# A change to a kernel

A Trainium2 kernel in Tile for eight cores. Each change is traced through the code before it is run; then its result is given, and at the end why.

## The inputs

From the reference program:

~~~python
kernel_name = 'mk_seq_postln_d1_jaxref_r8_f42381'
~~~

The reference program's inputs, by name, type and shape, before any split over the cores:

~~~text
L0_attn_hidden_states: bfloat16 [4, 512, 512]
L0_attn_wq: bfloat16 [512, 512]
L0_attn_bq: bfloat16 [512]
L0_attn_wk: bfloat16 [512, 512]
L0_attn_bk: bfloat16 [512]
L0_attn_wv: bfloat16 [512, 512]
L0_attn_bv: bfloat16 [512]
L0_attn_wl: bfloat16 [512, 512]
L0_attn_bl: bfloat16 [512]
L0_ffn_w1: bfloat16 [1376, 512]
L0_ffn_w2: bfloat16 [1376, 512]
L0_ffn_w3: bfloat16 [512, 1376]
~~~

## The kernel

This version passes the check below.

~~~python
import numpy as np
from concourse import mybir
from concourse.libnrt import PhysicalAddress, get_dma_mask_from_physical, logical_to_physical_core_id
from concourse.masks import make_identity
bf = mybir.dt.bfloat16
f32 = mybir.dt.float32
i16 = mybir.dt.int16
A = mybir.AluOpType
F = mybir.ActivationFunctionType
X = mybir.AxisListType.X
NF4 = np.array([-1.0, -0.6961928009986877, -0.5250730514526367, -0.39491748809814453,
                -0.28444138169288635, -0.18477343022823334, -0.09105003625154495, 0.0,
                0.07958029955625534, 0.16093020141124725, 0.24611230194568634,
                0.33791524171829224, 0.44070982933044434, 0.5626170039176941,
                0.7229568362236023, 1.0], dtype=np.float32)
BOUNDS = (NF4[:-1] + NF4[1:]) * np.float32(0.5)
KEY = 32767.0
GROUPS = [list(range(8))]
ACT_A = (3, 6, 9, 12)
ACT_B = (0, 2, 3, 5, 7, 9, 10, 12, 14)
def _bf16(v):
    u = np.array(v, np.float32).view(np.uint32)
    u = (u + 0x7FFF + ((u >> 16) & 1)) & 0xFFFF0000
    return float(u.astype(np.uint32).view(np.float32))
def _steps():
    out = [None] * 15
    at = 0.0
    for k in range(7, 15):
        d = _bf16(float(NF4[k + 1]) - at)
        at += d
        out[k] = (float(BOUNDS[k]) * KEY, A.is_gt, d)
    at = 0.0
    for k in range(6, -1, -1):
        d = _bf16(float(NF4[k]) - at)
        at += d
        out[k] = (float(BOUNDS[k]) * KEY, A.is_le, d)
    return out
def input_shard_spec():
    a = ("core_a", "core_b", "hbm")
    return {
        "L0_attn_hidden_states": (("core_a", "core_b"), "hbm", None),
        "L0_ffn_w1": (None, a),
        "L0_ffn_w2": (None, a),
        "L0_ffn_w3": (a, None),
    }
def kernel(tc, ins, outs):
    nc = tc.nc
    E = mybir.EngineType
    with tc.sbuf_pool(name="cst", bufs=1) as cst, tc.sbuf_pool(name="wk", bufs=2) as wk, \
            tc.sbuf_pool(name="stp", bufs=11) as stp, tc.psum_pool(name="pp", bufs=1) as pp, \
            tc.manual_schedule(engines={E.PE, E.Activation, E.DVE, E.Pool, E.SP}):
        _body(tc, ins, outs, cst, wk, stp, pp)
def _body(tc, ins, outs, cst, wk, stp, pp):
    nc = tc.nc
    E = mybir.EngineType
    V, S, P, T = nc.vector, nc.scalar, nc.gpsimd, nc.tensor
    x = ins["L0_attn_hidden_states"].rearrange("a s c -> (a s) c")
    w1, w2, w3 = ins["L0_ffn_w1"], ins["L0_ffn_w2"], ins["L0_ffn_w3"]
    out = outs[0].rearrange("a s c -> (a s) c")
    steps = _steps()
    def banks(b, n, name, dt=f32):
        return pp.tile([128, n, 512 if dt == f32 else 1024], dt, name=name, offset=2048 * b)
    warm = cst.tile([128, 512], bf, name="warm")
    V.memset(warm[:], 0.0)
    act0 = cst.tile([128, 1], f32, name="act0")
    wa = cst.tile([128, 2, 11, 64], bf, name="wa")
    for i, w in enumerate((w1, w2)):
        nc.sync.dma_start(out=wa[0:125, i, :, :], in_=w[0:1375, :].rearrange("(p t) c -> p t c", t=11))
        nc.scalar.dma_start(out=wa[125:128, i, :, :], in_=w[1375:1376, :].unsqueeze(0).broadcast_to([3, 11, 64]))
    S.activation(act0[:], warm[:, 0:1], F.Exp)
    xT = cst.tile([128, 4, 256], bf, name="xT")
    wqkvT = [cst.tile([128, 4, 512], bf, name=f"w{n}T") for n in "qkv"]
    nc.sync.dma_start_transpose(wqkvT[0][:], ins["L0_attn_wq"][:, :])
    nc.sync.dma_start_transpose(xT[:], x)
    nc.sync.dma_start_transpose(wqkvT[1][:], ins["L0_attn_wk"][:, :])
    nc.sync.dma_start_transpose(wqkvT[2][:], ins["L0_attn_wv"][:, :])
    wb = cst.tile([128, 26, 32], bf, name="wb")
    V.memset(wb[:], 0.0)
    w3f = w3.rearrange("d h -> (d h)").rearrange("(r f) -> r f", f=2752)
    wbf = wb[:].rearrange("p b c -> p (b c)")
    nc.sync.dma_start(out=wbf[0:32, 32:800], in_=w3f[:, 0:768])
    nc.sync.dma_start(out=wbf[32:64, 0:832], in_=w3f[:, 1344:2176])
    nc.sync.dma_start(out=wbf[64:96, 32:672], in_=w3f[:, 768:1408])
    nc.sync.dma_start(out=wbf[96:128, 0:640], in_=w3f[:, 2112:2752])
    xtok = cst.tile([128, 2, 512], bf, name="xtok")
    nc.sync.dma_start(out=xtok[:], in_=x.rearrange("(t p) c -> p t c", p=128))
    ident = cst.tile([128, 128], bf, name="ident")
    make_identity(nc, ident[:])
    bias = cst.tile([128, 3, 512], bf, name="bias")
    for i, n in enumerate("qkv"):
        src = ins[f"L0_attn_b{n}"].rearrange("(a n) -> a n", a=1)
        u = (0, 64, 0)[i]
        nc.gpsimd.dma_start(out=bias[u:u + 33:32, i, :], in_=src.broadcast_to([2, 512]))
    one0 = cst.tile([128, 128], bf, name="one0")
    V.memset(one0[:], 1.0)
    eps = cst.tile([128, 1], f32, name="eps")
    V.memset(eps[:], 1e-5)
    nhalf = cst.tile([128, 1], f32, name="nhalf")
    V.memset(nhalf[:], -0.5)
    thr = cst.tile([128, 15], f32, name="thr")
    scaled = {}
    for k in sorted(set(ACT_A) | set(ACT_B)):
        V.memset(thr[:, k:k + 1], -steps[k][0])
        scaled[k] = cst.tile([128, 128], bf, name=f"sc{k}")
        V.tensor_scalar(scaled[k][:], ident[:], abs(steps[k][2]) * 0.5, None, op0=A.mult)
    base = {name: sum(steps[k][2] * 0.5 for k in ks) for name, ks in (("a", ACT_A), ("b", ACT_B))}
    qd = cst.tile([128, 16, 32, 2], bf, name="qd")
    kd = []
    for t in range(2):
        z = cst.tile([128, 16, 32, 2], bf, name=f"kd{t}")
        P.memset(z[:, :, 16 - 16 * t:32 - 16 * t, :].rearrange("p a d b -> p a (d b)"), 0.0)
        kd.append(z)
    v2, v2z = [], []
    for t in range(2):
        z = cst.tile([128, 32, 18], bf, name=f"v2{t}")
        P.memset(z[:, :, 16:18], 1.0)
        v2.append(z)
        v2z.append(cst.tile([128, 32, 4, 18], bf, name=f"v2z{t}"))
    P.memset(v2z[0][:].rearrange("p j c d -> p (j c d)").bitcast(f32), 0.0)
    class Dequant:
        def __init__(self, name, keyf, width, act, matmuls, pool):
            self.name, self.keyf, self.width, self.mm, self.pool = name, keyf, width, matmuls, pool
            self.dve = [k for k in range(15) if k not in act]
            self.act = list(act)
            self.left = 15
            self.n = 0
            self.todo = []
        def _acc(self, src, eye):
            self.mm(src, eye, self.n == 0, self.n == self.left - 1)
            self.n += 1
        def step(self, n=1):
            for _ in range(n):
                k = self.dve.pop(0)
                th, op, d = steps[k]
                src = self.pool.tile([128, self.width], bf, name="step" + self.name)
                V.tensor_scalar(src[:], self.keyf, th, d, op0=op, op1=A.mult)
                self.todo.append((src, ident))
        def sign(self):
            k = self.act.pop(0)
            src = self.pool.tile([128, self.width], bf, name="step" + self.name)
            S.activation(src[:], self.keyf, F.Sign, bias=thr[:, k:k + 1])
            self.todo.append((src, scaled[k]))
        def sum(self, n=1):
            for _ in range(n):
                self._acc(*self.todo.pop(0))
    W12 = cst.tile([128, 8, 1376], bf, name="W12")
    W3T = cst.tile([128, 8, 11, 64], bf, name="W3T")
    every = [cst.tile([128, 8, n], bf, name=f"every{i}") for i, n in enumerate((512, 256, 256, 256, 256))]
    ama = cst.tile([128, 12, 2], bf, name="ama")
    V.memset(ama[:, 11, :], 0.0)
    keya = cst.tile([128, 11, 2, 64], i16, name="keya")
    rca = cst.tile([128, 11, 2], f32, name="rca")
    for w in range(2):
        V.tensor_reduce(ama[:, 0:11, w], wa[:, w], axis=X, op=A.max, apply_absolute_value=True)
    V.tensor_scalar(rca[:], ama[:, 0:11, :], 1.2e-38, None, op0=A.max)
    V.reciprocal(rca[:], rca[:])
    rck = cst.tile([128, 11], f32, name="rck")
    V.tensor_scalar(rck[:], rca[:, :, 1], KEY, None, op0=A.mult)
    P.tensor_tensor(out=keya[:, 0:7, 1, :], in0=wa[:, 1, 0:7], in1=rck[:, 0:7].unsqueeze(2).broadcast_to([128, 7, 64]),
                    op=A.mult)
    for w, t0 in ((0, 0), (1, 7)):
        V.scalar_tensor_tensor(keya[:, t0:11, w, :], wa[:, w, t0:11], KEY,
                               rca[:, t0:11, w].unsqueeze(2).broadcast_to([128, 11 - t0, 64]), op0=A.mult, op1=A.mult)
    xTp = cst.tile([128, 4, 2, 4, 32], bf, name="xTp")
    for n in range(4):
        P.tensor_copy(xTp[:, n], xT[:, n, :].rearrange("p (t j c) -> p t c j", t=2, c=4))
    P.memset(v2z[1][:].rearrange("p j c d -> p (j c d)").bitcast(f32), 0.0)
    for i, e in enumerate(every):
        p = slice(0, 128) if i == 0 else slice(64 * ((i - 1) % 2), 64 * ((i - 1) % 2) + 64)
        P.memset(e[p, 1:8, :].rearrange("p r f -> p (r f)").bitcast(f32), 0.0)
    D = [banks(i, 1, f"Da{i}")[:, 0] for i in range(4)]
    def mm_a(src, eye, start, stop):
        for j in range(4):
            n = 384 if j < 3 else 256
            for i in range(4):
                p = slice(32 * i, 32 * i + 32)
                T.matmul(D[i][32 * j:32 * j + 32, 0:n], lhsT=eye[p, p], rhs=src[p, 384 * j:384 * j + n],
                         start=start, stop=stop)
    x1s, x1T = [None, None], cst.tile([128, 2, 8, 128], bf, name="x1T")
    def scale_of(st, act=False):
        mv = wk.tile([128, 2], f32, name="mv")
        V.bn_aggr(mv[:], st[:])
        if act:
            rs = wk.tile([128, 1], f32, name="rs")
            S.activation(rs[:], mv[:, 1:2], F.Sqrt, bias=eps[:])
            V.reciprocal(rs[:], rs[:])
            return mv, rs
        ve = wk.tile([128, 1], f32, name="ve")
        V.tensor_scalar(ve[:], mv[:, 1:2], 1e-5, None, op0=A.add)
        rs = wk.tile([128, 1], f32, name="rs")
        P.tensor_tensor(out=rs[:], in0=ve[:], in1=nhalf[:], op=A.pow)
        return mv, rs
    def layernorm(r, o):
        st = wk.tile([128, 6], f32, name="st")
        V.bn_stats(st[:], r)
        mv, rs = scale_of(st)
        return lambda: V.tensor_scalar(o, r, mv[:, 0:1], rs[:], op0=A.subtract, op1=A.mult)
    qT = cst.tile([128, 32, 32], bf, name="qT")
    kz = cst.tile([128, 2, 32, 32], bf, name="kz")
    def turn(dst, src):
        V.transpose(dst.rearrange("p j h -> p (j h)").bitcast(f32).rearrange("p (j a) -> p a j", a=16),
                    src[:].rearrange("p a d b -> p (a d b)").bitcast(f32).rearrange("p (a d) -> p a d", a=16))
    def proj_bias(jobs):
        for ps, n, u in jobs:
            T.matmul(ps, lhsT=one0[u:u + 1, :], rhs=bias[u:u + 1, n, :], start=True, stop=False)
    def proj(ps, n, t):
        for c in range(4):
            l = xT[:, c, 128 * t:128 * t + 128] if n < 2 else xTp[:, c, t].rearrange("p c j -> p (c j)")
            T.matmul(ps, lhsT=l, rhs=wqkvT[n][:, c, :], start=False, stop=(c == 3))
    def evict_qk(ps, z, t):
        S.copy(z[:, :, 16 * t:16 * t + 16, :].rearrange("p a d b -> p a b d"),
               ps.rearrange("p (a b d) -> p a b d", a=16, b=2))
    def evict_v(ps, t):
        vt = wk.tile([128, 512], bf, name="vt")
        S.copy(vt[:], ps)
        return vt
    def turn_v(vt, t):
        V.transpose(v2[t][:].rearrange("p j d -> p (j d)").bitcast(f32).rearrange("p (j d) -> p d j", d=9)[:, 0:8, :],
                    vt[:].bitcast(f32).rearrange("p (t d) -> p d t", d=8))
    def spread_v(t):
        for c in range(4):
            cs = slice(32 * c, 32 * c + 32)
            P.tensor_copy(v2z[t][cs, :, c, :].bitcast(f32), v2[t][cs, :, :].bitcast(f32))
    def scores(sc):
        for m in range(8):
            for c in range(4):
                for g in range(4):
                    gs = slice(32 * g, 32 * g + 32)
                    o = sc[g][32 * c:32 * c + 32].rearrange("p (t m s) -> p t m s", t=2, m=8)
                    T.matmul(o[:, :, m, :], lhsT=qT[gs, 4 * m + c, :],
                             rhs=kz[gs, :, 4 * m + c, :], start=(m == 0), stop=False, skip_group_check=True)
    class Attention:
        def __init__(self, t, sc):
            self.t = t
            self.pr = wk.tile([128, 16, 32, 2], bf, name="pr")
            self.mx = [wk.tile([128, 8], bf, name=f"mx{g}") for g in range(4)]
            self.sv = [sc[g][:, 256 * t:256 * t + 256].rearrange("p (m s) -> p m s", s=32) for g in range(4)]
        def rowmax(self, gs=range(4)):
            for g in gs:
                V.tensor_reduce(self.mx[g][:], self.sv[g], axis=X, op=A.max, negate=True)
        def submax(self, gs=range(4)):
            for g in gs:
                T.matmul(self.sv[g], lhsT=ident[:], rhs=self.mx[g][:].unsqueeze(2).broadcast_to([128, 8, 32]),
                         start=False, stop=True, skip_group_check=True)
        def exp(self, gs=range(4)):
            for g in gs:
                S.activation(self.pr[:, 4 * g:4 * g + 4].rearrange("p a s b -> p a b s"),
                             self.sv[g].rearrange("p (a b) s -> p a b s", b=2), F.Exp, scale=0.25)
        def turn_p(self):
            self.pT = wk.tile([128, 16, 32, 2], bf, name="pT")
            V.transpose(self.pT[:].rearrange("p a t b -> p (a t b)").bitcast(f32),
                        self.pr[:].rearrange("p a t b -> p (a t b)").bitcast(f32))
        def context(self, most, last):
            self.cx = ((0, 28, most), (28, 32, last))
            for m in range(8):
                for g in range(4):
                    j = 8 * g + m
                    o = most[:, 72 * m:72 * m + 72] if m < 7 else last
                    T.matmul(o[32 * g:32 * g + 32, :], lhsT=self.pT[:, j // 2, :, j % 2],
                             rhs=v2z[self.t][:, j, :, :].rearrange("p c d -> p (c d)"),
                             start=(m in (0, 7)), stop=True, skip_group_check=True)
        def normalize(self):
            rc = wk.tile([128, 32], f32, name="rcs")
            cn = wk.tile([128, 32, 16], bf, name="cn")
            cv = [(slice(a, b), c.rearrange("p (m d) -> p m d", d=18)) for a, b, c in self.cx]
            for k, c in cv:
                V.reciprocal(rc[:, k], c[:, :, 16])
            for k, c in cv:
                V.tensor_tensor(out=cn[:, k], in0=c[:, :, 0:16],
                                in1=rc[:, k].unsqueeze(2).broadcast_to([128, k.stop - k.start, 16]), op=A.mult)
            self.ct = wk.tile([128, 512], bf, name="ct")
            V.transpose(self.ct[:].bitcast(f32).rearrange("p (h d) -> p d h", d=8),
                        cn[:].rearrange("p m d -> p (m d)").bitcast(f32).rearrange("p (j d) -> p d j", d=8))
        def residual(self, b):
            t = self.t
            self.r = banks(b, 1, f"res{t}")[:, 0]
            T.matmul(self.r, lhsT=ident[:], rhs=xtok[:, t, :], start=True, stop=False)
            T.matmul(self.r, lhsT=ident[:], rhs=self.ct[:], start=False, stop=True)
        def norm(self):
            x1s[self.t] = cst.tile([128, 512], bf, name=f"x1{self.t}")
            self.fin = layernorm(self.r, x1s[self.t][:])
        def turn_x(self):
            t = self.t
            for i, copy in enumerate((S.copy, V.tensor_copy)):
                pt = banks(i, 1, f"ptx{t}{i}", bf)[:, 0, 0:512].rearrange("p (q k) -> p q k", q=4)
                for q in range(4):
                    for u in range(2):
                        c = 64 * (4 * i + q)
                        T.transpose(pt[64 * u:64 * u + 64, q, :], x1s[t][:, c:c + 64], ident[:])
                copy(x1T[:, t, 4 * i:4 * i + 4], pt)
    hTs = [cst.tile([128, 11, 128], bf, name=f"hT{t}") for t in range(2)]
    HT = ((0, 4), (4, 8), (8, 11))
    def up_mm(t, n, b):
        h0, h1 = HT[n]
        gu = banks(b, 2, f"gu{t}{n}")
        def part(h):
            m = 128 if h < 10 else 96
            cols = slice(128 * (h - h0), 128 * (h - h0) + 128)
            for q in range(8):
                for u in range(2):
                    us = slice(64 * u, 64 * u + 64)
                    T.matmul(gu[0:m, u, cols], lhsT=W12[us, q, 128 * h:128 * h + m], rhs=x1T[us, t, q, :],
                             start=(q == 0), stop=(q == 7))
        return gu, part
    def up_all(t, n, b):
        gu, part = up_mm(t, n, b)
        for h in range(*HT[n]):
            part(h)
        return gu
    def up_act(t, n, gu):
        h0, h1 = HT[n]
        for a, b2, m in ((h0, h1, 128),) if h1 < 11 else ((h0, 10, 128), (10, 11, 96)):
            cs = slice(128 * (a - h0), 128 * (b2 - h0))
            sg = wk.tile([128, 512], bf, name="sg")
            S.activation(sg[0:m, cs], gu[0:m, 0, cs], F.Silu)
            V.tensor_tensor(out=hTs[t][0:m, a:b2, :].rearrange("p h k -> p (h k)"), in0=sg[0:m, cs],
                            in1=gu[0:m, 1, cs], op=A.mult)
    def down(t, bs):
        n = 512 // len(bs)
        y = [cst.tile([128, n], bf, name=f"y{t}{i}") for i in range(len(bs))]
        st = wk.tile([128, len(bs), 6], f32, name=f"st{t}")
        po = []
        for i, b in enumerate(bs):
            c = slice(n * i, n * i + n)
            po.append(banks(b, 1, f"po{t}{i}")[:, 0, 0:n])
            T.matmul(po[i], lhsT=ident[:], rhs=x1s[t][:, c], start=True, stop=False)
            for h in range(11):
                m = 128 if h < 10 else 96
                rhs = W3T[0:m, 8 * i // len(bs):8 * (i + 1) // len(bs), h, :]
                T.matmul(po[i], lhsT=hTs[t][0:m, h, :], rhs=rhs, start=False, stop=(h == 10))
            V.bn_stats(st[:, i, :], po[i])
        mv, rs = scale_of(st, act=t == 1)
        for i in range(len(bs)):
            V.tensor_scalar(y[i][:], po[i], mv[:, 0:1], rs[:], op0=A.subtract, op1=A.mult)
        return y
    qa = Dequant("a", keya[:].rearrange("p t w c -> p (t w c)"), 1408, ACT_A, mm_a, stp)
    warmup = banks(7, 1, "warmup")[:, 0]
    for _ in range(48):
        T.matmul(warmup[:, 0:144], lhsT=warm[:, 0:128], rhs=warm[:, 0:144], start=True, stop=True)
    ps = [banks(4 + i, 1, f"qk{i}")[:, 0] for i in range(4)]
    proj_bias([(ps[i], i // 2, 32 * i) for i in range(4)])
    for j in range(4):
        for i in range(4):
            p = slice(32 * i, 32 * i + 32)
            T.matmul(D[i][32 * j:32 * j + 32, 384:390], lhsT=ident[p, p],
                     rhs=ama[p, 3 * j:3 * j + 3, :].rearrange("p t w -> p (t w)"), start=True, stop=True)
            if j == 3:
                T.matmul(D[i][96:128, 256:384], lhsT=warm[p, 0:32], rhs=warm[p, 0:128], start=True, stop=True)
    amx = cst.tile([128, 4, 6], bf, name="amx")
    for i in range(4):
        S.copy(amx[:, i, :], D[i][:, 384:390])
    qa.step(2)
    qa.sign()
    qa.step(4)
    proj(ps[0], 0, 0)
    proj(ps[1], 0, 1)
    evict_qk(ps[0], qd, 0)
    evict_qk(ps[1], qd, 1)
    qa.sum(3)
    qa.sign()
    turn(qT[:], qd)
    qa.step(2)
    proj(ps[2], 1, 0)
    qa.sum(4)
    proj(ps[3], 1, 1)
    evict_qk(ps[2], kd[0], 0)
    turn(kz[:, 0], kd[0])
    qa.step(1)
    halves = cst.tile([128, 26], bf, name="halves")
    V.tensor_reduce(halves[:], wb[:], axis=X, op=A.max, apply_absolute_value=True)
    amb = cst.tile([128, 26], bf, name="amb")
    V.memset(amb[:], 0.0)
    for i in range(4):
        p = slice(32 * i, 32 * i + 32)
        o, n = (1, 12) if i % 2 == 0 else (0, 13)
        hv = halves[p, o:o + 2 * n].rearrange("p (k j) -> p k j", j=2)
        V.tensor_tensor(out=amb[p, o:o + 2 * n].rearrange("p (k j) -> p k j", j=2),
                        in0=hv[:, :, 0].unsqueeze(2).broadcast_to([32, n, 2]),
                        in1=hv[:, :, 1].unsqueeze(2).broadcast_to([32, n, 2]), op=A.max)
    rcb = cst.tile([128, 26], f32, name="rcb")
    V.tensor_scalar(rcb[:], amb[:], 1.2e-38, None, op0=A.max)
    V.reciprocal(rcb[:], rcb[:])
    wbn = cst.tile([128, 26, 32], f32, name="wbn")
    P.tensor_tensor(out=wbn[:], in0=wb[:], in1=rcb[:].unsqueeze(2).broadcast_to([128, 26, 32]), op=A.mult)
    qa.sign()
    evict_qk(ps[3], kd[1], 1)
    qa.sign()
    pv = [banks(4 + t, 1, f"v{t}")[:, 0] for t in range(2)]
    proj_bias([(pv[0], 2, 0), (pv[1], 2, 32)])
    vt = []
    for t in range(2):
        proj(pv[t], 2, t)
        vt.append(evict_v(pv[t], t))
    qa.sum(2)
    turn(kz[:, 1], kd[1])
    qa.step(2)
    sc = [banks(4 + g, 1, f"sc{g}")[:, 0] for g in range(4)]
    scores(sc)
    a0, a1 = Attention(0, sc), Attention(1, sc)
    turn_v(vt[0], 0)
    spread_v(0)
    keyb = cst.tile([128, 26, 32], i16, name="keyb")
    S.activation(keyb[:].rearrange("p b c -> p (b c)"), wbn[:].rearrange("p b c -> p (b c)"), F.Copy, scale=KEY)
    a0.rowmax()
    qa.sum(6)
    WIN = [(0, n) for n in range(6)] + [(1, n) for n in range(5)]
    def mm_b(src, eye, start, stop):
        for n in range(6):
            for a in range(2):
                if (a, n) in WIN:
                    p = slice(64 * a, 64 * a + 64)
                    T.matmul(D3[:, a, 64 * n:64 * n + 64], lhsT=src[p, 32 + 128 * n:160 + 128 * n],
                             rhs=eye[p, p], start=start and n == 0, stop=stop, skip_group_check=True)
    qb = Dequant("b", keyb[:].rearrange("p b c -> p (b c)"), 832, ACT_B, mm_b, stp)
    qb.sign()
    a0.submax()
    a0.exp()
    with tc.collective(replica_groups=GROUPS, shared_outs=[W12[:], W3T[:]] + [e[:] for e in every], sems=8) as cc:
        def broadcast(dst, src, n):
            inc = cc.remote_dma_broadcast_einops(dst, src, remote_sem=cc.sems[n], repeat="R p f -> S p R f")
            return lambda: cc.wait_inc(cc.sems[n], inc, acquire=[dst])
        def to_first(jobs):
            for arm in tc.SwitchCoreId([E.Pool]):
                r = arm.logical % 8
                phys = [logical_to_physical_core_id(arm.logical - r + k, arm.node_id_4, trn_type="TRN2") for k in range(8)]
                mask = [get_dma_mask_from_physical(p, phys[0]) for p in phys]
                pa = PhysicalAddress.from_phys(phys[0], node_id=arm.node_id_4)
                for e, p, y in jobs:
                    if r:
                        cc.remote_dma(every[e][p, r, :], y[p, :], remote_sem=cc.sems[3 + e], pid=pa.pnc,
                                      routing_id=pa.rid, dma_engine_mask=mask[r])
                    else:
                        cc.wait_inc(cc.sems[3 + e], sum(bin(m).count("1") for m in mask[1:]), acquire=[every[e][p, :, :]])
        m12 = cst.tile([128, 1408], bf, name="m12")
        dq = cst.tile([128, 4, 3, 128], bf, name="dq")
        def scale_a(i):
            V.scalar_tensor_tensor(dq[:, i].rearrange("p t (w c) -> p (t w) c", w=2),
                                   D[i][:, 0:384].rearrange("p (b c) -> p b c", c=64), base["a"],
                                   amx[:, i, :].unsqueeze(2).broadcast_to([128, 6, 64]), op0=A.add, op1=A.mult)
        def gather_a(e):
            pt = (zero[:, 0:384].bitcast(bf) if e == 0 else banks(2, 1, "pta1", bf)[:, 0, 0:768]).rearrange("p (i j t q) -> p i t j q", i=2, j=4, t=3)
            for i in range(2):
                for t in range(3):
                    T.transpose(pt[:, i, t], dq[:, 2 * e + i, t, :], ident[:])
            S.copy(m12[:, 704 * e:704 * e + 704].rearrange("p (i q u) -> p i u q", i=2, u=11),
                   pt.rearrange("p i t j q -> p i j t q").rearrange("p i j t q -> p i (j t) q")[:, :, 0:11, :])
            n = 704 if e == 0 else 672
            return broadcast(W12[:, :, 704 * e:704 * e + n], m12[:, 704 * e:704 * e + n], e)
        scale_a(0)
        scale_a(1)
        zero = banks(0, 1, "zero")[:, 0]
        g = [gather_a(0)]
        qb.sign()
        scale_a(2)
        a0.turn_p()
        a0.context(banks(1, 1, "cx0")[:, 0, 0:504], zero[:, 440:512])
        scale_a(3)
        a0.normalize()
        g.append(gather_a(1))
        amrb = cst.tile([128, 26, 32], bf, name="amrb")
        P.tensor_copy(amrb[:], amb[:].unsqueeze(2).broadcast_to([128, 26, 32]))
        for w in g:
            w()
        a1.rowmax((0, 1))
        D3 = banks(2, 2, "Db")
        qb.sign()
        qb.sign()
        a0.residual(1)
        a1.submax((0, 1))
        qb.sum(3)
        spin = banks(0, 1, "spin")[:, 0]
        T.matmul(spin, lhsT=warm[:, 0:128], rhs=warm[:], start=True, stop=True)
        a1.exp((0, 1))
        a0.norm()
        qb.sign()
        a1.rowmax((2, 3))
        a1.submax((2, 3))
        a1.exp((2, 3))
        qb.sum(1)
        a0.fin()
        a0.turn_x()
        a1.turn_p()
        turn_v(vt[1], 1)
        spread_v(1)
        qb.sign()
        qb.step(6)
        g00, up = up_mm(0, 0, 4)
        up(0)
        qb.sum(2)
        up(1)
        qb.sum(3)
        a1.context(sc[2][:, 0:504], sc[3][:, 0:72])
        qb.sign()
        qb.sign()
        qb.sign()
        pmb = banks(0, 2, "pmb", bf)
        amTb = cst.tile([128, 11, 64], bf, name="amTb")
        amv = amrb[:].rearrange("p b c -> p (b c)")
        for n in range(6):
            for a in range(2):
                if (a, n) in WIN:
                    p = slice(64 * a, 64 * a + 64)
                    T.transpose(pmb[:, a, 64 * n:64 * n + 64], amv[p, 32 + 128 * n:160 + 128 * n], ident[p, p])
        for a, (k0, k1) in enumerate(((0, 6), (6, 11))):
            S.copy(amTb[:, k0:k1, :].rearrange("p k d -> p (k d)"), pmb[:, a, 0:64 * (k1 - k0)])
        a1.normalize()
        qb.sum(6)
        a1.residual(0)
        up(2)
        m3 = cst.tile([128, 11, 64], bf, name="m3")
        for a, (k0, k1) in enumerate(((0, 6), (6, 11))):
            for q in range(2):
                V.scalar_tensor_tensor(m3[:, k0:k1, q::2],
                                       D3[:, a, 0:64 * (k1 - k0)].rearrange("p (k b r) -> p b k r", b=2, r=32)[:, q], base["b"],
                                       amTb[:, k0:k1, 32 * q:32 * q + 32], op0=A.add, op1=A.mult)
        broadcast(W3T[:].rearrange("p r t d -> p r (t d)"), m3[:].rearrange("p t d -> p (t d)"), 2)()
        a1.norm()
        a1.fin()
        up(3)
        up_act(0, 0, g00)
        u1 = up_all(0, 1, 6)
        up_act(0, 1, u1)
        a1.turn_x()
        u2 = up_all(0, 2, 4)
        up_act(0, 2, u2)
        u0 = up_all(1, 0, 0)
        (y0,) = down(0, (2,))
        up_act(1, 0, u0)
        to_first([(0, slice(0, 128), y0)])
        u1 = up_all(1, 1, 6)
        up_act(1, 1, u1)
        u2 = up_all(1, 2, 4)
        up_act(1, 2, u2)
        S.activation(act0[:], eps[:], F.Sqrt)
        y1 = down(1, (3, 2))
        to_first([(1 + i, slice(64 * (i % 2), 64 * (i % 2) + 64), y1[i // 2]) for i in range(4)])
    ov = out.rearrange("(r t p) c -> p r t c", p=128, t=2)
    nc.sync.dma_start(out=ov[:, 0, 0, :], in_=y0[:])
    nc.sync.dma_start(out=ov[:, 1:8, 0, :], in_=every[0][:, 1:8, :])
    for i in range(2):
        nc.scalar.dma_start(out=ov[:, 0, 1, 256 * i:256 * i + 256], in_=y1[i][:])
    for i in range(4):
        p = slice(64 * (i % 2), 64 * (i % 2) + 64)
        c = slice(256 * (i // 2), 256 * (i // 2) + 256)
        nc.sync.dma_start(out=ov[p, 1:8, 1, c], in_=every[1 + i][p, 1:8, :])
~~~

## The check

Each version is built for the chip and then run in the instruction-level simulator with its race detector on. The run must end, and the outputs must be finite and agree with the reference within bounds. A version can fail by a data race, a semaphore race, a deadlock, NaN or inf, wrong values, a read of memory that it has not written, or a refusal by the build. The simulator fills memory that was never written with NaN and refuses most reads of bytes that still belong to an earlier tile. Tile gives a tile its slot at its first write; tiles of one tag take their slots in the order in which the code first writes them, while other ready work may be reordered; a deadlock over slots is found when the kernel is built.

## Change 1, to the kernel above

~~~diff
--- before.py
+++ after.py
@@ -279,10 +279,10 @@
         def norm(self):
             x1s[self.t] = cst.tile([128, 512], bf, name=f"x1{self.t}")
             self.fin = layernorm(self.r, x1s[self.t][:])
-        def turn_x(self):
+        def turn_x(self, b=0):
             t = self.t
             for i, copy in enumerate((S.copy, V.tensor_copy)):
-                pt = banks(i, 1, f"ptx{t}{i}", bf)[:, 0, 0:512].rearrange("p (q k) -> p q k", q=4)
+                pt = banks(b + i, 1, f"ptx{t}{i}", bf)[:, 0, 0:512].rearrange("p (q k) -> p q k", q=4)
                 for q in range(4):
                     for u in range(2):
                         c = 64 * (4 * i + q)
@@ -467,46 +467,52 @@
         qb.sign()
         a0.residual(1)
         a1.submax((0, 1))
+        pmb = banks(0, 1, "pmb", bf)[:, 0]
+        amv = amrb[:].rearrange("p b c -> p (b c)")
+        for a in range(2):
+            p = slice(64 * a, 64 * a + 64)
+            for n in range(6 - a):
+                T.transpose(pmb[:, 384 * a + 64 * n:384 * a + 64 * n + 64], amv[p, 32 + 128 * n:160 + 128 * n], ident[p, p])
+            T.transpose(pmb[:, 896:1024], warm[:, 0:128], ident[:])
+        amTb = cst.tile([128, 11, 64], bf, name="amTb")
         qb.sum(3)
-        spin = banks(0, 1, "spin")[:, 0]
-        T.matmul(spin, lhsT=warm[:, 0:128], rhs=warm[:], start=True, stop=True)
         a1.exp((0, 1))
         a0.norm()
-        qb.sign()
+        S.copy(amTb[:].rearrange("p k d -> p (k d)"), pmb[:, 0:704])
         a1.rowmax((2, 3))
         a1.submax((2, 3))
         a1.exp((2, 3))
         qb.sum(1)
         a0.fin()
+        turn_v(vt[1], 1)
+        spread_v(1)
+        qb.step(2)
         a0.turn_x()
         a1.turn_p()
-        turn_v(vt[1], 1)
-        spread_v(1)
-        qb.sign()
-        qb.step(6)
+        qb.sign()
+        qb.sign()
+        qb.step(4)
         g00, up = up_mm(0, 0, 4)
         up(0)
+        up(1)
+        a1.context(sc[2][:, 0:504], sc[3][:, 0:72])
+        up(2)
+        up(3)
+        qb.sign()
+        qb.sign()
+        qb.sign()
         qb.sum(2)
-        up(1)
-        qb.sum(3)
-        a1.context(sc[2][:, 0:504], sc[3][:, 0:72])
-        qb.sign()
-        qb.sign()
-        qb.sign()
-        pmb = banks(0, 2, "pmb", bf)
-        amTb = cst.tile([128, 11, 64], bf, name="amTb")
-        amv = amrb[:].rearrange("p b c -> p (b c)")
-        for n in range(6):
-            for a in range(2):
-                if (a, n) in WIN:
-                    p = slice(64 * a, 64 * a + 64)
-                    T.transpose(pmb[:, a, 64 * n:64 * n + 64], amv[p, 32 + 128 * n:160 + 128 * n], ident[p, p])
-        for a, (k0, k1) in enumerate(((0, 6), (6, 11))):
-            S.copy(amTb[:, k0:k1, :].rearrange("p k d -> p (k d)"), pmb[:, a, 0:64 * (k1 - k0)])
         a1.normalize()
-        qb.sum(6)
-        a1.residual(0)
-        up(2)
+        g01, up = up_mm(0, 1, 0)
+        up(4)
+        up(5)
+        a1.residual(6)
+        up(6)
+        up(7)
+        qb.sum(9)
+        a1.norm()
+        up_act(0, 0, g00)
+        a1.fin()
         m3 = cst.tile([128, 11, 64], bf, name="m3")
         for a, (k0, k1) in enumerate(((0, 6), (6, 11))):
             for q in range(2):
@@ -514,15 +520,10 @@
                                        D3[:, a, 0:64 * (k1 - k0)].rearrange("p (k b r) -> p b k r", b=2, r=32)[:, q], base["b"],
                                        amTb[:, k0:k1, 32 * q:32 * q + 32], op0=A.add, op1=A.mult)
         broadcast(W3T[:].rearrange("p r t d -> p r (t d)"), m3[:].rearrange("p t d -> p (t d)"), 2)()
-        a1.norm()
-        a1.fin()
-        up(3)
-        up_act(0, 0, g00)
-        u1 = up_all(0, 1, 6)
-        up_act(0, 1, u1)
-        a1.turn_x()
+        up_act(0, 1, g01)
         u2 = up_all(0, 2, 4)
         up_act(0, 2, u2)
+        a1.turn_x(6)
         u0 = up_all(1, 0, 0)
         (y0,) = down(0, (2,))
         up_act(1, 0, u0)
~~~

### Trace

1. The hunks, in order.
   - `turn_x(self, b=0)`: the tile `ptx{t}{i}` moves from bank `i` to bank `b + i`.
   - After `a1.submax((0, 1))`: `pmb` becomes one bf16 bank at offset 0 (1024 columns), with eleven 64-column transposes and two 128-column transposes of `warm`. `amTb` is created here.
   - `spin` (bank 0) is removed, one `qb.sign()` is removed, and the `amTb` copy takes the place of that sign.
   - `turn_v`, `spread_v(1)` and `qb.step(2)` go before `a0.turn_x()`. Two signs and `step(4)` come after `a1.turn_p()`.
   - `up(0..3)` (banks 4, 5) surround `a1.context`. `g01` (banks 0, 1) is built with `up(4..7)`, and `a1.residual` moves to bank 6.
   - `qb.sum(9)`, `a1.norm()`, `up_act(0, 0, g00)` and `a1.fin()` now precede `m3`.
   - After the broadcast: `up_act(0, 1, g01)`, `u2`, and then `a1.turn_x(6)`.

2. Layout of the new `pmb`. For a=0, n=0..5 the outputs are columns 0:64 to 320:384. For a=1, n=0..4 they are 384:448 to 640:704. The filler takes 896:1024, whose last byte is 2047, so it stays in one bank. `S.copy(amTb..., pmb[:, 0:704])` therefore gives k=0..5 from a=0 and k=6..10 from a=1, at 64k. The old code placed k 0..5 from `pmb[:, 0, 0:384]` and 6..10 from `pmb[:, 1, 0:320]`, so the mapping is the same. All 704 columns on 128 partitions are written, since each input is 64 partitions by 128 columns. The input `amv` is bf16, and so are `warm` and the output, as a transpose needs.

3. Do the transposes use unlike row tiles in one bank? For a=0 the operands sit on partitions 0:64 and for a=1 on 64:128. The old form gave each `a` its own bank; now both write bank 0. The Trainium skill's PSUM page warns that different row tiles may not access one bank at the same time, and that queue order alone does not keep them apart. This is the serious suspicion.

4. The test of it is the line `T.transpose(pmb[:, 896:1024], warm[:, 0:128], ident[:])`, inside the `a` loop but after the `n` loop. The order on the array is six transposes on rows 0:64, one on rows 0:128, five on rows 64:128, one on rows 0:128. The full-height one shares rows 0:64 with what precedes it and rows 64:128 with what follows. The concurrency that the TensorE page describes is between instructions on disjoint row groups, and matmuls start and complete in program order. No two neighbours here have disjoint rows, and 128 streamed columns stand between the two halves. The passing kernel also puts a short-row write and a full-row write next to each other in one bank: `proj_bias` with K=1, then `proj` with K=128 into the same `ps`. The suspicion closes on the filler, with some residue as to how the detector models it.

5. Who owns bank 0 before `pmb`? `zero` holds the e=0 transposes and the last context block. Its last reader is `a0.normalize()`, issued earlier. `pmb` is last read by the `amTb` copy, which precedes `a0.turn_x()` in the code, so `ptx00` can take bank 0. `gu01` takes banks 0 and 1 after the two `turn_x` copies. In bank 1 the chain is `cx0`, `res0` (last read by `a0.fin()`), `ptx01`, `gu01`. Finally `u0 = up_all(1, 0, 0)` follows `up_act(0, 1, g01)`. No old tile is touched after its successor's first write.

6. Banks 4 to 7. `gu00` takes banks 4 and 5; `sc[0]` and `sc[1]` are last read by `a1.exp((0, 1))`, earlier. `a1.context(sc[2]..., sc[3]...)` still owns 6 and 7, and `a1.normalize()` reads both. `a1.residual(6)` comes after that normalize and needs its `ct` anyway. `a1.turn_x(6)` puts `ptx10` on bank 6 after `a1.fin()` read `res1`, and `ptx11` on bank 7 after `sc[3]`. `up_all(0, 2, 4)` follows `up_act(0, 0, g00)`, and `up_all(1, 1, 6)` follows the `ptx` copies. The old `residual(0)` would have met `gu01` in bank 0; the new argument avoids that.

7. The count of the second dequantization. Signs: 1 before the collective, 1 after `gather_a(0)`, 2, 2, 3, making 9 = len(ACT_B). Steps: 2 + 4 = 6. Sums: 3 + 1 + 2 + 9 = 15, so `start` falls on the first and `stop` on the fifteenth. At each sum the list is long enough: 4 made before `sum(3)`, 1 left for `sum(1)`, 11 queued before `sum(2)`, then 9.

8. Can eleven queued tiles block with `bufs=11`? Instances 5 to 15 are outstanding together, exactly 11. Instance 12 needs the slot of instance 1 and instance 15 that of instance 4. Instances 1 to 4 are consumed by `sum(3)` and `sum(1)`, which stand earlier on TensorE and need only tiles made earlier. There is no twelfth outstanding tile.

9. Wait cycles between engines. TensorE at `pmb` needs `amrb`, which Pool writes before `for w in g: w()`. ScalarE's `amTb` copy needs only those transposes. TensorE's `a0.turn_x` needs `a0.fin()`, earlier on VectorE; its copies precede the two new signs on ScalarE and `turn_p` on VectorE. `a1.context` needs `pT` and `v2z[1]`, both produced by earlier code. `sum(9)` needs steps and signs already issued. `up_act(0, 0, g00)` needs `up(0..3)`, complete before `sum(2)`. Each dependency points back in code order, so no cycle forms.

10. The split up-projection. `up` is rebound by `g01, up = up_mm(0, 1, 0)` after `up(3)`, and HT[1] is (4, 8), so `up(4)` writes columns 0:128 and `up(7)` 384:512. Row half u always goes to bank b+u, and each column group runs q=0..7 before the next starts in that bank. `a1.residual(6)` between `up(5)` and `up(6)` touches only bank 6. W12 was acquired by `w()`, and `x1T[:, 0]` is written by `a0.turn_x()`.

11. Rotating `wk` tiles. `mv`, `rs` and `ve` have two slots; token tile 0 and token tile 1 use one each, and a0's are finished at `a0.fin()`. The third `mv`, in `down(0, ...)`, comes after both `fin` calls. `sg` inside `up_act(0, 0, g00)` has another tag than what `a1.fin()` later reads. `pT`, `cn` and `ct` keep two instances each.

12. The removed `spin` has no reader. The W3T broadcast keeps its source `m3`, its semaphore 2 and its acquire; `down` still reads W3T after it. `a1.norm()`'s Pool `pow` now precedes the wait, which removes a delay and adds no dependency. `x1s[1]` is written before `a1.turn_x(6)`, and `x1T[:, 1]` before `up_all(1, 0, 0)`.

13. Weighing. Slots, bank lifetimes, counts and layouts all close. The riskiest new access is the pair of row tiles in bank 0 for `pmb`; the full-height `T.transpose(pmb[:, 896:1024], warm[:, 0:128], ident[:])` between them closes it. A bank conflict there is the leading alternative. The forecast is that the version passes.

Verdict before the run: it passes the check (chance of passing: 86 in 100).

### Result

The version failed with a data race.

~~~text
concourse.bass_interp.WorkerRaceCondition: Worker process crashed during simulation: 2 (exit code 1), 3 (exit code 1), 5 (exit code 1), 7 (exit code 1), 8 (exit code 1)
Worker 2 raised bass_rust.PsumBankConflict: PSUM bank conflict (core 1): PE WRITE(pmb_886) and the earlier PE WRITE(pmb_886) both use PSUM bank 0, partitions 0-31, and nothing orders them: the earlier instruction is PE instruction #1048 and engine PE is only synchronized with PE instructions through #1028. PSUM collision: two Tensor Engine matmuls from different row tiles (stationary operands at SBUF partitions 0 and 64, tiling mode 64x128) write the same PSUM bank quadrant (partitions 0-127 and 0-127) without ordering. The PE array runs different row tiles of one tiling mode concurrently; on  [cut]
Prior Instruction I-892 :  PE Matmult out=[dt.bfloat16@pmb_886_set+320:[[1024, 128], [1, 64]]] in=[dt.bfloat16@ident_133_set:[[128, 64], [1, 64]], dt.bfloat16@amrb_870_set+672:[[832, 64], [1, 128]]] start_tensor_calc=True stop_tensor_calc=True is_transpose=True tile_size=(64, 128) tile_position=(0, 0) ldweights=False  layer=timed_kernel
Current Instruction I-894 :  PE Matmult out=[dt.bfloat16@pmb_886_set+384:[[1024, 128], [1, 64]]] in=[dt.bfloat16@ident_133_set+8256:[[128, 64], [1, 64]], dt.bfloat16@amrb_870_set+53280:[[832, 64], [1, 128]]] start_tensor_calc=True stop_tensor_calc=True is_transpose=True tile_size=(64, 128) tile_position=(64, 0) ldweights=False  layer=timed_kernel
Prior Instruction Traceback:
File "kernel.py", line 52, in kernel
_body(tc, ins, outs, cst, wk, stp, pp)
File "kernel.py", line 475, in _body
T.transpose(pmb[:, 384 * a + 64 * n:384 * a + 64 * n + 64], amv[p, 32 + 128 * n:160 + 128 * n], ident[p, p])
~~~

## Trying a fix

Step 3 raised this hazard and step 4 wrongly closed it. The prior I-892 is a=0, n=5: `pmb` column 320, `amrb` offset 32+640=672, tile position (0, 0). The current I-894 is a=1, n=0: column 384, offset 64*832+32=53280, position (64, 0). Both are 64x128 tiles writing bank 0. The earlier instruction is PE #1048, while the synchronization reaches only #1028; the filler transpose of `warm` between the halves supplies queue order, which the check does not accept. The change set this off by folding the two banks of `pmb` into one. Banks 1 and 4 to 7 are occupied here, and `D3` takes 2 and 3 at `qb.sum(3)`, so a second bank would delay the early transposes or those sums. A repair must remove the row tiles: one 128-row transpose per window yields both halves. The other printed row-tile pairs keep separate banks.

~~~diff
--- before.py
+++ after.py
@@ -470,9 +470,7 @@
         pmb = banks(0, 1, "pmb", bf)[:, 0]
         amv = amrb[:].rearrange("p b c -> p (b c)")
-        for a in range(2):
-            p = slice(64 * a, 64 * a + 64)
-            for n in range(6 - a):
-                T.transpose(pmb[:, 384 * a + 64 * n:384 * a + 64 * n + 64], amv[p, 32 + 128 * n:160 + 128 * n], ident[p, p])
-            T.transpose(pmb[:, 896:1024], warm[:, 0:128], ident[:])
+        pmv = pmb[:, 0:768].rearrange("p (a n d) -> p a n d", a=2, n=6)
+        for n in range(6):
+            T.transpose(pmv[:, :, n, :], amv[:, 32 + 128 * n:160 + 128 * n], ident[:])
         amTb = cst.tile([128, 11, 64], bf, name="amTb")
         qb.sum(3)
~~~

Every `pmb` transpose now uses all 128 rows, so no two row tiles meet in bank 0. Input partition 64a+d lands at column 384a+64n+d, exactly where the copy of columns 0:704 expects it; columns 704:768 stay unread, and the last input window ends at 800 of 832. The strided output has a precedent in `gather_a`, with even, aligned runs. The main risk is a later fault hidden by the early stop, but the bank lifetimes and the eleven queued tiles recount correctly. Chance of passing: 87 in 100.

The patched version was refused by the build.

~~~text
(TensorTensor: I-208)Source Kernel "test_kernel:timed_kernel"File "kernel.py",line 159 [ERROR] [NCC_EBIR028] Integer TensorTensor operation mult requires matching dtypes for all operands, got in0=bfloat16 in1=float32 out=int16 - All operands of an integer TensorTensor operation on Pool must have the same dtype. Shift operations are the exception where in1 (shift amount) must be uint32.
~~~

### A second try, on top of the first

The run does not settle the first patch: the bank conflict is not reported, but the build refused the version, so a simulator result is not shown. The new fault is elsewhere. I-208, line 159, is the Pool `tensor_tensor` with `in0=wa` in bfloat16, `in1=rck` in float32 and `out=keya` in int16. The build treats an int16 output as an integer multiply, for which Pool needs one dtype on all operands. Neither change 1 nor the first patch touches this line; why it surfaces only now is not shown. A repair must form these keys legally and leave their rounding alone. The `V.scalar_tensor_tensor` beside it already makes blocks 7:11 of the same weight, and all blocks of the other, so it can take 0:7 too. Then `rck` has no reader. The other Pool `tensor_tensor` outputs, `wbn` and `rs`, are float32.

~~~diff
--- before.py
+++ after.py
@@ -155,11 +155,7 @@
     V.tensor_scalar(rca[:], ama[:, 0:11, :], 1.2e-38, None, op0=A.max)
     V.reciprocal(rca[:], rca[:])
-    rck = cst.tile([128, 11], f32, name="rck")
-    V.tensor_scalar(rck[:], rca[:, :, 1], KEY, None, op0=A.mult)
-    P.tensor_tensor(out=keya[:, 0:7, 1, :], in0=wa[:, 1, 0:7], in1=rck[:, 0:7].unsqueeze(2).broadcast_to([128, 7, 64]),
-                    op=A.mult)
-    for w, t0 in ((0, 0), (1, 7)):
-        V.scalar_tensor_tensor(keya[:, t0:11, w, :], wa[:, w, t0:11], KEY,
-                               rca[:, t0:11, w].unsqueeze(2).broadcast_to([128, 11 - t0, 64]), op0=A.mult, op1=A.mult)
+    for w in range(2):
+        V.scalar_tensor_tensor(keya[:, :, w, :], wa[:, w], KEY,
+                               rca[:, :, w].unsqueeze(2).broadcast_to([128, 11, 64]), op0=A.mult, op1=A.mult)
     xTp = cst.tile([128, 4, 2, 4, 32], bf, name="xTp")
     for n in range(4):
~~~

Both weights now take the form that the kernel already used for the whole of `w1`, with the same operand and output dtypes, so the Pool refusal has no line left. The product wa*KEY*rca equals the former one up to float32 rounding, and `keya` is still complete before `qa.step(2)`. No slot or bank changes. What remains is a further build refusal, or a simulator fault in the rescheduled part that neither run has ruled out. Chance of passing: 84 in 100.

The patched version passed the check.

The run confirms that both patches together pass; the patched version was not run on a chip. The `pmb` patch cures the bank conflict and keeps the early transposes. That patch alone was refused by the build, and the `keya` patch was not run without it. "A repair must remove the row tiles" was too strict: a bank for each row tile, or a real wait between the halves, would also meet the rule. The second gives up Pool's share of `keya`, blocks 0:7, beside VectorE. A float32 product on Pool, then a cast as in `wbn` and `keyb`, is an untested other place. "No slot or bank changes" is false of slots: `rck` is gone.

## Why change 1 failed

The rule is in the first message and the Trainium skill's PSUM page: different row tiles may not access one PSUM bank at the same time, and software must synchronize them. Before the change the old `pmb[:, a, ...]` gave each half its own bank. The filler adds no wait. With all 128 partitions read by each transpose, `pmb` has no pair of row tiles left.

The second message gives its own rule: an integer multiply by `tensor_tensor` on Pool needs one dtype on all operands, shifts being the exception. The refused line also stands in the starting kernel, which is stated to pass, and no run shows why the refusal appeared only in the first try. The message names only the operand dtypes of that line, and nothing of `pmb`.

The page reports collisions between row tiles on silicon. Whether a full-height transpose in between prevents one on a chip was not run here.

The trace in hindsight. Step 3 found the hazard and even the rule that queue order is not enough. Step 4 then dropped it: "The suspicion closes on the filler". It assumed, without a rule, that a full-height transpose orders the two halves. What it cited was program order of matmuls and shared rows; the page that says matmuls start and complete in program order also lets row tiles overlap.

Its precedent was true but did not fit: `proj_bias` followed by `proj` puts a short row tile before a full one in each bank, never two different row tiles of one mode.

The printed kernel showed the convention that was broken. `D[i]`, `sc[g]`, `gu[0:m, u, cols]` and `D3[:, a, ...]` each give one row tile its own bank. Step 13 ranked the fault as the main alternative but repeated the wrong closure. The recounts in steps 7 and 8 hold, and the patched version passed with that schedule unaltered.

Step 12 erred on a side point: `cc.wait_inc` declares a count and holds back accesses to `W3T`, so the wait never delayed the Pool `pow`; the fault does not turn on it. The later refusal of the `keya` line lies outside the change's hunks, where a trace of the change had no cause to look.

To carry over. When a change packs TensorE outputs from different row tiles of one tiling mode (operands at different start partitions) into the same quadrant of one PSUM bank, look for a real synchronization between them, or give each row tile its own bank; a full-height transpose issued in between did not count as one for the detector.
